# A change to a kernel

A Trainium2 kernel in raw Bass. Each change is traced through the code before it is run; then its result is given, and at the end why.

## The inputs

From the reference program:

~~~python
kernel_name = 'mk_gnn_preln_d4_gnn_r64_5a35c5'
~~~

The reference program's inputs, by name, type and shape:

~~~text
x: float32 [10000, 512]
src: int32 [5000]
dst: int32 [5000]
edge_attr_128: float32 [5000, 128]
edge_type_8: int32 [5000]
edge_weight: float32 [5000]
L0_gnn_W1: float32 [640, 1280]
L0_gnn_b1: float32 [1280]
L0_gnn_W2: float32 [1280, 1280]
L0_gnn_b2: float32 [1280]
L0_gnn_W3: float32 [1792, 640]
L0_gnn_b3: float32 [640]
L0_gnn_W4: float32 [640, 512]
L0_gnn_b4: float32 [512]
L1_gnn_W: float32 [512, 512]
L1_gnn_a_src: float32 [8, 64]
L1_gnn_a_dst: float32 [8, 64]
L1_gnn_et_emb: float32 [8, 8]
L1_gnn_ln_gamma: float32 [512]
L1_gnn_ln_beta: float32 [512]
L2_gnn_W: float32 [512, 512]
L2_gnn_b: float32 [512]
L3_gnn_W_gcn: float32 [512, 128]
L3_gnn_b_gcn: float32 [128]
L3_gnn_W_fc: float32 [512, 128]
L3_gnn_b_fc: float32 [512]
~~~

## The kernel

This version passes the check below. Parts that the changes do not touch are left out, as marked.

~~~python
import concourse.bass as bass
from concourse import mybir
from contextlib import ExitStack
F32 = mybir.dt.float32
F32R = mybir.dt.float32r
I32 = mybir.dt.int32
U32 = mybir.dt.uint32
U16 = mybir.dt.uint16
ALU = mybir.AluOpType
ACT = mybir.ActivationFunctionType
P = 128
NODES = 10000
# ... lines 13 to 24 left out
GROUP = 4
NEW = P - 1
ET = 40
EG = ET // GROUP
ER = EG // 2
NT = 80
NG = NT // GROUP
NR = NG // 2
ROWS_E = ET * P
ROWS_N = NT * P
ROWS_T = ROWS_E + ET
# ... lines 36 to 74 left out
    def sem(self, name):
        self.sems.append(self.nc.alloc_semaphore(name))
        return self.sems[-1]
# ... lines 78 to 87 left out
def split_on_act(act, raw, hi, loaded, count, hi_done):
    act.wait_ge(loaded, count)
# ... lines 90 to 93 left out
def three(pe, out, a, b, first, last):
# ... lines 95 to 97 left out
    return pe.matmul(out, al, bh, start=False, stop=last)
def prepare(nc, core, a, keep, l0):
    sem = core.sem
# ... lines 101 to 111 left out
    with ExitStack() as st:
# ... lines 113 to 117 left out
        last = sb("last", [P, ET])
# ... lines 119 to 146 left out
        def blocks(engine, body):
            with engine.Fori(0, KH // 2 - 1) as it:
# ... lines 149 to 152 left out
        with nc.Block() as block:
# ... lines 154 to 224 left out
            def _(dve):
# ... lines 226 to 241 left out
                step(dve.tensor_tensor(last[:, :], dst_i[:, :], nxt_i[:, :], ALU.not_equal))
                step(dve.tensor_tensor(val[:, :], last[:, :], slot_i[:, :], ALU.mult))
# ... lines 244 to 247 left out
                step(dve.tensor_tensor(val2[:, :], last[:, :], move[:, :], ALU.mult))
# ... lines 249 to 293 left out
                with dve.Fori(0, KH // 2 - 1) as it:
# ... lines 295 to 361 left out
def layer0_edges(nc, core, a, keep, l0, T0):
    sem = core.sem
    idx_staged, go = sem("b_idx"), sem("b_go")
    x_loaded = [sem("b_x0"), sem("b_x1")]
    attr_loaded = [sem("b_attr0"), sem("b_attr1")]
    dve_init = sem("b_init")
    ln_step, var_ready, std_ready, norm_ready, h_ready = (sem("b_" + n) for n in ("lnstep", "var", "std", "norm", "h"))
# ... lines 369 to 376 left out
    with ExitStack() as st:
# ... lines 378 to 397 left out
        with nc.Block() as block:
            @block.gpsimd
            def _(pool):
                with pool.Fori(0, ER + 1) as r:
# ... lines 402 to 405 left out
                    for i in range(2 * GROUP):
                        pool.indirect_dma_start(X[:, i // GROUP, i % GROUP, :], None, a["x"][:, :],
                                                bass.IndirectOffsetOnAxis(idx[:, i:i + 1], 0),
                                                bounds_check=NODES - 1, oob_is_err=False).then_inc(x_loaded[i // GROUP], 16)
                    pool.wait_ge(x_loaded[0], r * 64 + 64)
                    pool.wait_ge(x_loaded[1], r * 64 + 64)
                    pool.sem_inc(go, 1)
            @block.sync
            def _(sp):
                for b in range(2):
                    sp.dma_start(attr[:, b, :, :], a["attr_win"][:, b, :, :]).then_inc(attr_loaded[b], 16)
                with sp.Fori(0, ER) as r:
# ... lines 418 to 425 left out
                for b in range(2):
                    sp.wait_ge(attr_loaded[b], 16 * (ER + 1))
            @block.scalar
            def _(act):
# ... lines 430 to 433 left out
                def norm_rows(first):
                    for i in (first, first + 1):
                        xi = X[:, i // GROUP, i % GROUP, :]
                        relu_norm(act, xi, xi, stt, i).then_inc(h_ready, 1)
                def norm(r):
# ... lines 439 to 460 left out
                def edge_rows(r, t):
                    nr, nb, during, last = turn_plan(r, t)
# ... lines 463 to 474 left out
                    transposed(nr, nb, last)
                act.wait_ge(dve_init, 4)
                norm(0)
                transposed(0, 0, range(KI))
                with act.Fori(0, ER) as r:
# ... lines 480 to 495 left out
            def _(dve):
# ... lines 497 to 501 left out
                def norm(r):
                    dve.wait_ge(x_loaded[0], r * 64 + 64)
                    dve.wait_ge(x_loaded[1], r * 64 + 64)
# ... lines 505 to 530 left out
                def edge_rows(r, t):
                    nr, nb, during, last = turn_plan(r, t)
# ... lines 533 to 545 left out
                    transposed(nr, nb, last)
                norm(0)
                transposed(0, 0, range(KI))
                with dve.Fori(0, ER) as r:
# ... lines 550 to 554 left out
                    for m in range(KH):
# ... lines 556 to 559 left out
                        if m == 4:
                            norm(r + 1)
# ... lines 562 to 565 left out
            def _(pe):
                def transpose(r, b, chunks):
                    for c in chunks:
                        k = 5 * b + c
                        if c == 0:
                            pe.wait_ge(h_ready, r * 8 + (4 * b + 4))
# ... lines 572 to 588 left out
                def second(r, b, j):
                    t = 4 * b + j
                    nr, nb, during, last = turn_plan(r, t)
# ... lines 592 to 603 left out
                    transpose(nr, nb, last)
# ... lines 605 to 616 left out
                with pe.Fori(0, ER) as r:
# ... lines 618 to 629 left out
def layer0_nodes(nc, core, a, keep, T0, x1):
    sem = core.sem
    w3_loaded, w_loaded, w_hi, w_lo, init = sem("c_w3"), sem("c_w"), sem("c_whi"), sem("c_wlo"), sem("c_init")
    x_loaded = [sem("c_x0"), sem("c_x1")]
# ... lines 634 to 636 left out
    ln_step, var_ready, std_ready, norm_ready, h_ready = (sem("c_" + n) for n in ("lnstep", "var", "std", "norm", "h"))
# ... lines 638 to 642 left out
    GT = 2 * GROUP
    with ExitStack() as st:
# ... lines 645 to 662 left out
        with nc.Block() as block:
            @block.sync
            def _(sp):
                def load(g, b):
                    sp.dma_start(X[:, b, :, :], group_rows(a["x"], g, F)).then_inc(x_loaded[b], 16)
# ... lines 668 to 686 left out
                with sp.Fori(0, NR - 2) as r:
# ... lines 688 to 695 left out
                for r in (NR - 2, NR - 1):
                    sp.wait_ge(tp_ready, r * TPR + 2 * KF)
                    for b in range(2):
                        if r == NR - 1:
                            load(b, b)
                        elif b:
                            load_last(X, b, x_loaded)
# ... lines 703 to 712 left out
                for b in range(2):
                    sp.wait_ge(stored[b], 16 * NR)
                    sp.wait_ge(x_loaded[b], 16 * (NR + 1) + 32 * b)
            @block.gpsimd
            def _(pool):
# ... lines 718 to 721 left out
                def round_(r, late):
                    pool.tensor_copy(idx[:, :], keep["slot"][:, bass.ds(r * GT, GT)]).then_inc(idx_staged, 1)
                    pool.wait_ge(idx_staged, r + 1)
                    pool.wait_ge(u_out, r * (2 * GT) + 4)
                    pool.sem_inc(go, 1)
                    for i in range(GT):
                        pool.indirect_dma_start(G[:, i // GROUP, i % GROUP, :], None, T0[:, :],
                                                bass.IndirectOffsetOnAxis(idx[:, i:i + 1], 0),
                                                bounds_check=ROWS_E - 1, oob_is_err=False).then_inc(run_loaded[i // GROUP], 16)
                    for b in range(2):
                        pool.wait_ge(res_loaded[b], r * 16 + (16 + late * b))
                        pool.tensor_tensor(XB[:, b, :, :], XB[:, b, :, :], over(b4[:, :].unsqueeze(1), [P, GROUP, F]),
                                           ALU.add).then_inc(res_ready, 1)
                    for b in range(2):
                        pool.wait_ge(run_loaded[b], r * 64 + 64)
                    pool.sem_inc(go, 1)
                with pool.Fori(0, NR - 1) as r:
                    round_(r, 0)
                round_(NR - 1, 32)
            @block.scalar
            def _(act):
# ... lines 743 to 746 left out
                def norm_rows(first):
                    for i in (first, first + 1):
                        x = X[:, i // GROUP, i % GROUP, :]
                        relu_norm(act, x, x, stt, i).then_inc(h_ready, 1)
# ... lines 751 to 767 left out
                with act.Fori(0, NR) as r:
# ... lines 769 to 778 left out
            def _(dve):
                def stats(r, late, first):
                    if first % GROUP == 0:
                        b = first // GROUP
                        dve.wait_ge(x_loaded[b], r * 16 + (16 + late * b))
# ... lines 784 to 820 left out
                def round_(r, late):
                    for j in range(GROUP):
                        add_run(r, 0, j)
                    for j in range(GROUP):
                        add_run(r, 1, j)
                        hidden(r, 0, Z_SLOT[j])
                        stats(r + 1, late, 2 * j)
                    for j in range(GROUP):
                        if j == 0:
                            scale(r + 1)
                        add_residual(r, 0, j)
                        hidden(r, 1, Z_SLOT[j])
                    for j in range(GROUP):
                        add_residual(r, 1, j)
                        turned_rows(r + 1, (2 * j, 2 * j + 1))
# ... lines 836 to 841 left out
                with dve.Fori(0, NR - 2) as r:
                    round_(r, 0)
                for r in (NR - 2, NR - 1):
                    round_(r, 32)
            @block.tensor
            def _(pe):
# ... lines 848 to 852 left out
                def turn_rows(r, chunks):
                    for k in chunks:
                        b, c = k // KF, k % KF
                        if c == 0:
                            pe.wait_ge(h_ready, r * GT + (GROUP * b + GROUP))
# ... lines 858 to 889 left out
                with pe.Fori(0, NR) as r:
# ... lines 891 to 901 left out
def layer1_messages(nc, core, a, keep, x1, msg, logit):
    sem = core.sem
# ... lines 904 to 906 left out
    x_loaded = [sem("d_x0"), sem("d_x1")]
    ln_step, var_ready, std_ready, norm_ready, h_ready = (sem("d_" + n) for n in ("lnstep", "var", "std", "norm", "h"))
# ... lines 909 to 913 left out
    with ExitStack() as st:
# ... lines 915 to 931 left out
        with nc.Block() as block:
# ... lines 933 to 943 left out
            def _(pool):
                pool.memset(diag[:, :, :, :], 0.0).then_inc(diag_set, 1)
                def gather(g, b, before, turned):
                    pool.wait_ge(x_loaded[b], before)
# ... lines 948 to 954 left out
                    for i in range(2 * GROUP):
                        pool.indirect_dma_start(X[:, b, i // GROUP, i % GROUP, :], None, x1[:, :],
                                                bass.IndirectOffsetOnAxis(idx[:, b, i:i + 1], 0),
                                                bounds_check=ROWS_N - 1, oob_is_err=False).then_inc(x_loaded[b], 16)
# ... lines 959 to 961 left out
                with pool.Fori(0, ER) as r:
                    gather(r * 2 + 1, 1, r * 128, r * 16)
                    gather(r * 2 + 2, 0, r * 128 + 128, r * 16 + 8)
                pool.wait_ge(x_loaded[0], 128 * (ER + 1))
                pool.wait_ge(x_loaded[1], 128 * ER)
                pool.sem_inc(go, 1)
            @block.scalar
            def _(act):
# ... lines 970 to 973 left out
                def norm_rows(g, b, q, rows):
                    act.wait_ge(norm_ready, g * 2 + (q + 1))
                    for j in rows:
                        x = X[:, b, q, j, :]
                        relu_norm(act, x, x, stt, GROUP * q + j).then_inc(h_ready, 1)
# ... lines 979 to 998 left out
                with act.Fori(0, ER) as r:
# ... lines 1000 to 1021 left out
            def _(dve):
                def stats(b, q, loaded):
                    if q == 0:
                        dve.wait_ge(x_loaded[b], loaded)
# ... lines 1026 to 1067 left out
                with dve.Fori(0, ER) as r:
# ... lines 1069 to 1084 left out
            def _(pe):
# ... lines 1086 to 1095 left out
                def turn(g, b, q, chunks):
                    pe.wait_ge(h_ready, g * 8 + (GROUP * q + GROUP))
# ... lines 1098 to 1117 left out
                with pe.Fori(0, ER) as r:
# ... lines 1119 to 1143 left out
def layer1_softmax(nc, core, a, keep, logit, match):
    sem = core.sem
    loaded, same_ready, turned, flat, fwd_done, bwd_done, shifted, exped, back, out_done = (
        sem("s_" + n) for n in ("loaded", "same", "turned", "flat", "fwd", "bwd", "shift", "exp", "back", "out"))
    built = sem("s_built")
    with ExitStack() as st:
# ... lines 1150 to 1157 left out
        with nc.Block() as block:
            @block.sync
            def _(sp):
                sp.dma_start(ids[:, :], a["dst_flat"].broadcast_to([HEADS, ROWS_E])).then_inc(loaded, 16)
# ... lines 1162 to 1181 left out
            def _(dve):
# ... lines 1183 to 1188 left out
                dve.wait_ge(loaded, 16)
# ... lines 1190 to 1199 left out
def layer1_sums(nc, core, a, keep, msg, prob, match, T1):
    sem = core.sem
    init, weighed, y_hi, y_lo, sum_ready, row_ready = (sem("e_" + n) for n in ("init", "weighed", "yhi", "ylo", "sum", "row"))
# ... lines 1203 to 1206 left out
    with ExitStack() as st:
# ... lines 1208 to 1217 left out
        with nc.Block() as block:
            @block.sync
            def _(sp):
                with sp.Fori(0, EG) as g:
# ... lines 1222 to 1229 left out
            def _(act):
                with act.Fori(0, EG) as g:
# ... lines 1232 to 1237 left out
            def _(pool):
                pool.wait_ge(init, 1)
                with pool.Fori(0, EG) as g:
                    for j in range(GROUP):
                        t = g * GROUP + j
                        pool.wait_ge(y_lo, t + 1)
# ... lines 1244 to 1250 left out
            def _(dve):
# ... lines 1252 to 1254 left out
                def split(g, j):
                    dve.wait_ge(y_hi, g * GROUP + (j + 1))
                    dve.tensor_tensor(Yl[:, j, :], Y[:, j, 0, :], Yh[:, j, :].bitcast(F32), ALU.subtract).then_inc(y_lo, 1)
# ... lines 1258 to 1271 left out
                def group(g, last):
                    for j in range(GROUP):
                        if j < GROUP - 2:
                            split(g, j + 2)
                        elif not last:
# ... lines 1277 to 1280 left out
                with dve.Fori(0, EG - 1) as g:
# ... lines 1282 to 1287 left out
            def _(pe):
                pe.sem_inc(y_lo, GROUP)
# ... lines 1290 to 1294 left out
                for g in range(EG):
                    for j in range(GROUP):
                        t = g * GROUP + j
                        pe.wait_ge(y_lo, t + (1 + GROUP))
# ... lines 1299 to 1314 left out
def layer1_nodes(nc, core, a, keep, x1, T1, x2):
    sem = core.sem
    w_loaded, init, idx_staged, go = sem("n_w"), sem("n_init"), sem("n_idx"), sem("n_go")
    x_loaded = [sem("n_x0"), sem("n_x1")]
    run_loaded = [sem("n_g0"), sem("n_g1")]
    ln_step, var_ready, std_ready, norm_ready, h_ready = (sem("n_" + n) for n in ("lnstep", "var", "std", "norm", "h"))
    ln2_step, var2_ready, std2_ready, norm2_ready, n_ready = (sem("n2_" + n) for n in ("lnstep", "var", "std", "norm", "n"))
    res_ready, added, times_gamma, out_ready = sem("n_res"), sem("n_added"), sem("n_gamma"), sem("n_out")
    stored = sem("n_stored")
    GT = 2 * GROUP
    with ExitStack() as st:
# ... lines 1326 to 1333 left out
        def rounds(engine, body):
            with engine.Fori(0, NR // 2 - 1) as q:
# ... lines 1336 to 1341 left out
        with nc.Block() as block:
            @block.sync
            def _(sp):
                sp.dma_start(gamma[:, :], a["L1_gnn_ln_gamma"].rearrange("(o n) -> o n", o=1).broadcast_to([P, F])).then_inc(w_loaded, 16)
                sp.dma_start(beta[:, :], a["L1_gnn_ln_beta"].rearrange("(o n) -> o n", o=1).broadcast_to([P, F])).then_inc(w_loaded, 16)
                def load(q, rb):
                    for b in range(2):
                        sp.dma_start(X[:, rb, b, :, :], group_rows(x1, q * 4 + (2 * rb + b), F)).then_inc(x_loaded[rb], 16)
# ... lines 1350 to 1360 left out
            def _(pool):
# ... lines 1362 to 1364 left out
                def gather(q, rb):
# ... lines 1366 to 1369 left out
                    for i in range(GT):
                        pool.indirect_dma_start(G[:, rb, i // GROUP, i % GROUP, :], None, T1[:, :],
                                                bass.IndirectOffsetOnAxis(idx[:, i:i + 1], 0),
                                                bounds_check=ROWS_T - 1, oob_is_err=False).then_inc(run_loaded[rb], 16)
                    pool.wait_ge(run_loaded[rb], q * 128 + 128)
                    pool.sem_inc(go, 1)
                def body(q, rb, one_more, two_more):
                    r = q * 2 + rb
                    pool.wait_ge(h_ready, r * GT + GT)
# ... lines 1379 to 1389 left out
            def _(act):
                def norm1(q, rb):
# ... lines 1392 to 1396 left out
                    for i in range(GT):
                        relu_norm(act, H[:, i // GROUP, i % GROUP, :], X[:, rb, i // GROUP, i % GROUP, :], one, i).then_inc(h_ready, 1)
# ... lines 1399 to 1412 left out
            def _(dve):
                dve.wait_ge(w_loaded, 32)
                def stats1(q, rb, rows):
                    if 0 in rows:
                        dve.wait_ge(x_loaded[rb], q * 32 + 32)
# ... lines 1418 to 1429 left out
                def body(q, rb, one_more, two_more):
# ... lines 1431 to 1433 left out
                    for i in range(GT + 1):
                        if i < GT:
                            dve.wait_ge(h_ready, r * GT + (i + 1))
# ... lines 1437 to 1450 left out
                        stats1(*nxt, (2,))
                    dve.wait_ge(std2_ready, r + 1)
                    layer_norm_scale(dve, two, ln2_step, r * 9 + 9, norm2_ready)
                    if one_more:
                        stats1(*nxt, (3, 4, 5, 6, 7))
                        mean1(*nxt)
                    dve.wait_ge(stored, r * 32)
                    dve.tensor_copy(O[:, :, :, F:XW].rearrange("p b j c -> p (b j) c"),
                                    over(keep["dis"][:, bass.ds(r * GT, GT)].unsqueeze(2), [P, GT, XW - F])).then_inc(times_gamma, 1)
                    for i in range(GT + 1):
                        if i < GT:
                            dve.wait_ge(n_ready, r * GT + (i + 1))
                            dve.tensor_tensor(sums[i], sums[i], gamma[:, :], ALU.mult).then_inc(times_gamma, 1)
                        if i == GT - 1 and one_more:
                            scale1(*nxt)
                        if i:
                            if (i - 1) % GROUP == 0:
                                dve.wait_ge(res_ready, r * 2 + ((i - 1) // GROUP + 1))
                            dve.wait_ge(times_gamma, r * 9 + (i + 1))
                            dve.tensor_tensor(O[:, (i - 1) // GROUP, (i - 1) % GROUP, 0:F], sums[i - 1],
                                              X[:, rb, (i - 1) // GROUP, (i - 1) % GROUP, :], ALU.add).then_inc(out_ready, 1)
                stats1(0, 0, range(GT))
                mean1(0, 0)
                scale1(0, 0)
                rounds(dve, body)
# ... lines 1476 to 1482 stand in the diff
    stored = [sem(f"f_st{b}") for b in range(GROUP)]
    RS = 2
    GT = 2 * GROUP
    W = XW
    HW = W // 2
    with ExitStack() as st:
        sb = lambda n, s, d=F32: core.sb(st, "f_" + n, s, d)
        X = sb("X", [P, ET, XW])
        stt = core.stats(st, "f")
        zeros = sb("zeros", [P, HW])
        heads = sb("heads", [P, ET, ET], F32R)
        Yh, Yl = sb("Yh", [P, GROUP, W], F32R), sb("Yl", [P, GROUP, W], F32R)
        T = sb("T", [P, GROUP, W])
        s = core.ps(st, "f_s_ps", [P, 2 * RS, 512])
        c = core.ps(st, "f_c_ps", [P, 2, 512])
        def tile(r, i, width=F):
            return X[:, bass.ds(r * GT + i, 1), 0:width].rearrange("p o f -> p (o f)")
        with nc.Block() as block:
            @block.sync
            def _(sp):
                with sp.Fori(0, EG) as g:
                    for j in range(GROUP):
                        for h in range(2):
                            sp.wait_ge(t_out[h], g * GROUP + (j + 1 + RS))
                        sp.dma_start(T2[bass.ds((g * GROUP + j) * P, P), :], T[:, j, 0:F + 2]).then_inc(stored[j], 16)
                for h in range(2):
                    sp.wait_ge(t_out[h], ET + 1 + RS)
                sp.dma_start(T2[ROWS_E:ROWS_T, :], T[0:ET, 0, 0:F + 2]).then_inc(stored[0], 16)
                for j in range(GROUP):
                    sp.wait_ge(stored[j], 16 * EG + (16 if j == 0 else 0))
# ... lines 1513 to 1524 stand in the diff
                    relu_norm(act, tile(r, i), tile(r, i), stt, i).then_inc(h_ready, 1)
                def root(r):
                    act.wait_ge(var_ready, r * GT + GT)
                    layer_norm_std(act, stt, keep["eps"]).then_inc(std_ready, 1)
                    act.wait_ge(norm_ready, r + 1)
                def split(r, i):
                    act.wait_ge(h_ready, r * GT + (i + 1))
                    act.wait_ge(masked, r + (i // GT + 1))
                    act.wait_ge(row_ready, r * GT + (i + 1))
                    act.copy(Yh[:, i % GROUP, :], tile(r, i, W)).then_inc(y_hi, 1)
                def out(r, i):
                    j = i % GROUP
                    act.wait_ge(sum_ready, r * GT + (i + 1))
                    act.wait_ge(stored[j], r * 32 + 16 * (i // GROUP))
                    act.copy(T[:, j, HW:W], s[:, 2 * (i % RS) + 1, 0:HW]).then_inc(t_out[1], 1)
                def round_(r, last):
                    for i in range(GT):
                        if not (last and i >= GT - 2):
                            split(r, i + 2)
                        out(r, i)
                        if i >= GROUP and not last:
                            if i == GROUP:
                                root(r + 1)
                            norm_row(r + 1, 2 * i - GT)
                            norm_row(r + 1, 2 * i - GT + 1)
# ... lines 1550 to 1553 left out
                split(0, 1)
                with act.Fori(0, ER - 1) as r:
                    round_(r, False)
                round_(ER - 1, True)
                act.wait_ge(row_ready, ET + GROUP + 1)
                act.wait_ge(stored[0], 16 * EG)
                act.copy(T[0:ET, 0, HW:W], c[0:ET, 1, 0:HW]).then_inc(t_out[1], 1)
            @block.vector
            def _(dve):
                dve.memset(zeros[:, :], 0.0).then_inc(init, 1)
                head_matrix(dve, keep, heads).then_inc(init, 1)
                def stats(r, i):
                    dve.bn_stats(stt["raw"][:, i, :], tile(r, i)).then_inc(ln_step, 1)
                def scale(r):
                    ends = X[:, bass.ds(r * GT, GT), F:XW]
                    own = X[0:1, bass.ds(r * GT, GT), F:XW]
                    dve.tensor_scalar(own, own, 0.0, None, ALU.mult).then_inc(masked, 1)
                    dve.wait_ge(ln_step, r * 10 + GT)
                    dve.sem_inc(stt["go"], 1)
                    for i in range(GT):
                        dve.bn_aggr(stt["mv"][:, i, :], stt["raw"][:, i, :]).then_inc(var_ready, 1)
                    dve.wait_ge(masked, r + 1)
                    dve.wait_ge(std_ready, r + 1)
                    layer_norm_scale(dve, stt, ln_step, r * 10 + 9, norm_ready, ends[:, :, 0])
                def split(r, i):
# ... lines 1579 to 1591 stand in the diff
                            split(r, i + 2)
                        dve.wait_ge(sum_ready, r * GT + (i + 1))
                        dve.wait_ge(stored[j], r * 32 + 16 * (i // GROUP))
# ... lines 1595 to 1610 stand in the diff
            @block.tensor
            def _(pe):
                pe.sem_inc(t_out[0], RS)
                pe.sem_inc(t_out[1], RS)
                pe.sem_inc(row_ready, GROUP)
                pe.wait_ge(init, 2)
                for h in range(2):
                    pe.matmul(c[0:ET, h, 0:HW], zeros[:, 0:ET], zeros[:, :], start=True, stop=False)
                for r in range(ER):
                    for i in range(GT):
                        j, b = i % GROUP, i % RS
                        t = r * GT + i
                        pe.wait_ge(y_lo, t + 1)
                        for h in range(2):
                            pe.wait_ge(t_out[h], t + 1)
                        own = match[:, t, :]
                        head = heads[:, t, :]
                        for h in range(2):
                            w = slice(HW * h, HW * h + HW)
                            pe.matmul(s[:, 2 * b + h, 0:HW], own, Yh[:, j, w], start=True, stop=False)
                            mm = pe.matmul(s[:, 2 * b + h, 0:HW], own, Yl[:, j, w], start=False, stop=True)
                        mm.then_inc(sum_ready, 1)
                        for h in range(2):
                            w = slice(HW * h, HW * h + HW)
                            pe.matmul(c[0:ET, h, 0:HW], head, Yh[:, j, w], start=False, stop=False)
# ... lines 1636 to 1640 left out
def layer2_nodes(nc, core, a, keep, x2, T2, x3):
    sem = core.sem
    w_loaded, w_hi, w_lo, init = sem("g_w"), sem("g_whi"), sem("g_wlo"), sem("g_init")
    idx_staged, go = sem("g_idx"), sem("g_go")
    RING = 4
    x_loaded = [sem(f"g_x{u}") for u in range(RING)]
    run_loaded, stored = ([sem(f"g_{n}{b}") for b in range(2)] for n in ("run", "st"))
    ln_step, var_ready, std_ready, norm_ready, h_ready = (sem("g_" + n) for n in ("lnstep", "var", "std", "norm", "h"))
# ... lines 1649 to 1652 left out
    with ExitStack() as st:
# ... lines 1654 to 1668 left out
        def groups(engine, body):
            with engine.Fori(0, NG // RING - 1) as it:
# ... lines 1671 to 1678 left out
        with nc.Block() as block:
            @block.sync
            def _(sp):
                def load(it, u):
                    sp.dma_start(X[:, u, :, :], group_rows(x2, it * RING + u, XW)).then_inc(x_loaded[u], 16)
# ... lines 1684 to 1699 left out
            def _(pool):
                pool.memset(G[:, :, :, :], 0.0).then_inc(init, 1)
                pool.wait_ge(init, 1)
                def gather(it, u):
# ... lines 1704 to 1711 left out
                    for j in range(GROUP):
                        pool.indirect_dma_start(G[:, b, j, :], None, T2[:, :],
                                                bass.IndirectOffsetOnAxis(idx[:, b, j:j + 1], 0),
                                                bounds_check=ROWS_T - 1, oob_is_err=False).then_inc(run_loaded[b], 16)
# ... lines 1716 to 1728 left out
            def _(act):
# ... lines 1730 to 1733 left out
                def norm_rows(it, u, rows):
# ... lines 1735 to 1737 left out
                    for j in rows:
                        relu_norm(act, H[:, u % 2, j, :], X[:, u, j, 0:F], stt, GROUP * (u % 2) + j).then_inc(h_ready, 1)
# ... lines 1740 to 1747 left out
                def body(it, u):
                    nxt = (it, u + 1) if u < 3 else (it + 1, 0)
                    two = (it, u + 2) if u < 2 else (it + 1, u - 2)
                    turn, norm = there(it, u, 1), there(it, u, 2)
                    if turn:
                        turned(*nxt, 0)
                    if norm:
# ... lines 1755 to 1758 left out
                    if norm:
                        norm_rows(*two, (0, 1))
                    relu(it, u, 1)
                    if norm:
# ... lines 1763 to 1766 left out
                    if norm:
# ... lines 1768 to 1778 left out
            def _(dve):
                def stats(it, u):
                    dve.wait_ge(x_loaded[u], it * 16 + 16)
# ... lines 1782 to 1804 left out
                def add_runs(it, u, rows):
                    for j in rows:
                        h = H[:, u % 2, j, :]
                        dve.wait_ge(h_ready, it * 16 + (4 * u + j + 1))
# ... lines 1809 to 1822 left out
                def body(it, u):
                    nxt = (it, u + 1) if u < 3 else (it + 1, 0)
                    two = (it, u + 2) if u < 2 else (it + 1, u - 2)
                    turn, norm = there(it, u, 1), there(it, u, 2)
                    if norm:
# ... lines 1828 to 1831 left out
                    if norm:
# ... lines 1833 to 1836 left out
                    if norm:
# ... lines 1838 to 1843 left out
                    if norm:
# ... lines 1845 to 1862 left out
                        mm = pe.transpose(tp[:, c % 2, j * P:(j + 1) * P], H[:, u % 2, j, c * P:(c + 1) * P], keep["ident"][:, :])
                    mm.then_inc(tp_ready, 1)
                def product(it, u, j):
                    pe.wait_ge(biased, it * 16 + (4 * u + j + 1))
                    for c in range(KF):
                        if j == 0:
                            pe.wait_ge(tp_free, it * 16 + (4 * u + c + 1 + 2))
                        mm = three(pe, o[:, j, :], (hTh[:, u % 2, c, j * P:(j + 1) * P], hTl[:, u % 2, c, j * P:(j + 1) * P]),
                                   (Wh[:, c, :], Wl[:, c, :]), c == 0, c == KF - 1)
                    mm.then_inc(o_ready, 1)
                def body(it, u):
                    nxt = (it, u + 1) if u < 3 else (it + 1, 0)
                    for j in range(GROUP):
                        product(it, u, j)
                        if there(it, u, 1):
                            for c in ((0,), (1,), (2, 3), ())[j]:
                                turn(*nxt, c)
                pe.sem_inc(tp_free, 2)
                pe.sem_inc(biased, GROUP)
                pe.sem_inc(out_ready, GROUP)
                for c in range(KF):
                    turn(0, 0, c)
                pe.wait_ge(w_lo, 1)
                groups(pe, body)
def layer3_edges(nc, core, a, keep, x3, match, T3):
# ... lines 1888 to 1894 stand in the diff
    y_read = sem("h_yread")
    sum_ready, rows_done, row_hi, row_lo = (sem("h_" + n) for n in ("sum", "rows", "rowhi", "rowlo"))
    sum_hi, sum_lo, z_ready, z_out = sem("h_sumhi"), sem("h_sumlo"), sem("h_z"), sem("h_zout")
    stored = [sem(f"h_st{b}") for b in range(GROUP)]
    D = FE
    GP = GROUP * P
    with ExitStack() as st:
        sb = lambda n, s, d=F32: core.sb(st, "h_" + n, s, d)
        X = sb("X", [P, ET, F])
        H = sb("H", [P, 2, GROUP, F])
        stt = core.stats(st, "h")
        hTh, hTl = sb("hTh", [P, KF, GP], F32R), sb("hTl", [P, KF, GP], F32R)
        Wraw, Wh, Wl = sb("Wraw", [P, KF, D]), sb("Wh", [P, KF, D], F32R), sb("Wl", [P, KF, D], F32R)
        Wf, Wfh, Wfl = sb("Wf", [P, F]), sb("Wfh", [P, F], F32R), sb("Wfl", [P, F], F32R)
        bg, bgw = sb("bg", [P, 1]), sb("bgw", [P, P])
        bf, const = sb("bf", [P, F]), sb("const", [P, F])
        M = sb("M", [P, GP])
        Y = sb("Y", [P, GROUP, D])
        zeros = sb("zeros", [P, P])
        heads = sb("heads", [P, ET, ET], F32R)
        Ch, Cl = sb("Ch", [P, ET], F32R), sb("Cl", [P, ET], F32R)
        Sh, Sl = sb("Sh", [P, GP], F32R), sb("Sl", [P, GP], F32R)
        Z = sb("Z", [P, GROUP, F])
        tp = core.ps(st, "h_tp_ps", [P, 2, 512])
        m = core.ps(st, "h_m_ps", [P, 512])
        y = core.ps(st, "h_y_ps", [P, 512])
        sT = core.ps(st, "h_s_ps", [P, 512])
        cT = core.ps(st, "h_c_ps", [P, 512])
        z = core.ps(st, "h_z_ps", [P, 2, 512])
        def both(b):
            return slice(GROUP * b, GROUP * b + GROUP)
        def rounds(engine, body):
            with engine.Fori(0, ER - 1) as r:
                for b in range(2):
                    body(r * 2 + b, b, True, True)
            body(EG - 2, 0, True, False)
            body(EG - 1, 1, False, False)
        with nc.Block() as block:
            @block.sync
            def _(sp):
                sp.dma_start(Wraw[:, :, :], a["L3_gnn_W_gcn"].rearrange("(k p) n -> p k n", p=P)).then_inc(w_loaded, 16)
                sp.dma_start(Wf[:, :], a["WfT"]).then_inc(w_loaded, 16)
                sp.dma_start(bg[:, :], a["L3_gnn_b_gcn"].rearrange("(p o) -> p o", o=1)).then_inc(w_loaded, 16)
                sp.dma_start(bf[:, :], a["L3_gnn_b_fc"].rearrange("(o n) -> o n", o=1).broadcast_to([P, F])).then_inc(w_loaded, 16)
                with sp.Fori(0, EG) as g:
                    for j in range(GROUP):
                        sp.wait_ge(z_out, g * GROUP + (j + 1 + 2))
                        sp.dma_start(T3[bass.ds((g * GROUP + j) * P, P), :], Z[:, j, :]).then_inc(stored[j], 16)
                sp.wait_ge(z_out, ET + 1 + 2)
                sp.dma_start(T3[ROWS_E:ROWS_T, :], Z[0:ET, 0, :]).then_inc(stored[0], 16)
                for j in range(GROUP):
                    sp.wait_ge(stored[j], 16 * EG + (16 if j == 0 else 0))
# ... lines 1947 to 1958 stand in the diff
                    act.wait_ge(var_ready, g * 4 + 4)
                    act.activation(stt["std"][:, both(b)], stt["mv"][:, both(b), 1], ACT.Sqrt, bias=keep["eps"][:, 0:1]).then_inc(std_ready, 1)
                def norm_rows(g, b, rows):
                    act.wait_ge(norm_ready, g + 1)
                    for j in rows:
                        relu_norm(act, H[:, b, j, :], X[:, bass.ds(g * GROUP + j, 1), :].rearrange("p o f -> p (o f)"),
                                  stt, GROUP * b + j).then_inc(h_ready, 1)
                def turned(g, c):
                    act.wait_ge(m_ready, g)
                    act.wait_ge(tp_ready, g * 4 + (c + 1))
                    act.copy(hTh[:, c, :], tp[:, c % 2, :]).then_inc(hT_hi, 1)
                def messages(g):
                    act.wait_ge(m_ready, g + 1)
                    act.wait_ge(y_ready, g)
                    act.copy(M[:, :], m[:, :]).then_inc(m_out, 1)
                def body(g, b, turn, norm):
                    if turn:
                        for c in range(KF):
                            turned(g + 1, c)
                    act.wait_ge(sum_ready, g + 1)
                    act.wait_ge(z_ready, g * GROUP)
                    act.copy(Sh[:, :], sT[:, :]).then_inc(sum_hi, 1)
                    if norm:
                        root(g + 2, b)
                        norm_rows(g + 2, b, (0, 1))
                    if turn:
                        messages(g + 1)
                    if norm:
# ... lines 1987 to 1999 left out
            def _(dve):
                def stats(g, b, j):
                    dve.bn_stats(stt["raw"][:, GROUP * b + j, :], X[:, bass.ds(g * GROUP + j, 1), :].rearrange("p o f -> p (o f)")
                                 ).then_inc(ln_step, 1)
                def mean(g, b):
                    dve.wait_ge(ln_step, g * 5 + 4)
                    dve.sem_inc(stt["go"], 1)
                    for i in range(GROUP * b, GROUP * b + GROUP):
                        dve.bn_aggr(stt["mv"][:, i, :], stt["raw"][:, i, :]).then_inc(var_ready, 1)
                def scale(g, b):
                    n = both(b)
                    dve.wait_ge(std_ready, g + 1)
                    dve.reciprocal(stt["rstd"][:, n], stt["std"][:, n]).then_inc(ln_step, 1)
                    dve.wait_ge(ln_step, g * 5 + 5)
                    dve.scalar_tensor_tensor(out=stt["shift"][:, n], in0=stt["mv"][:, n, 0], scalar=-1.0, in1=stt["rstd"][:, n],
                                             op0=ALU.mult, op1=ALU.mult).then_inc(norm_ready, 1)
                def turned(g, c):
                    dve.wait_ge(hT_hi, g * 4 + (c + 1))
                    dve.tensor_tensor(hTl[:, c, :], tp[:, c % 2, :], hTh[:, c, :].bitcast(F32), ALU.subtract).then_inc(tp_free, 1)
                def weigh(g):
                    dve.wait_ge(y_ready, g + 1)
                    dve.wait_ge(y_read, g)
                    dve.tensor_tensor(Y[:, :, :], y[:, :].rearrange("p (j d) -> p j d", d=D),
                                      over(keep["wgt"][:, bass.ds(g * GROUP, GROUP)].unsqueeze(2), [P, GROUP, D]),
                                      ALU.mult).then_inc(y_out, 1)
                def out(g, j):
                    dve.wait_ge(z_ready, g * GROUP + (j + 1))
# ... lines 2027 to 2036 stand in the diff
                    if norm:
                        mean(g + 2, b)
                    dve.wait_ge(sum_hi, g + 1)
                    dve.tensor_tensor(Sl[:, :], sT[:, :], Sh[:, :].bitcast(F32), ALU.subtract).then_inc(sum_lo, 1)
                    if norm:
                        scale(g + 2, b)
                    out(g, 0)
                    out(g, 1)
                    if turn:
                        weigh(g + 1)
                    out(g, 2)
                    out(g, 3)
# ... lines 2049 to 2056 stand in the diff
                split_on_dve(dve, Wraw[:, :, :], Wh[:, :, :], Wl[:, :, :], w_hi, 1, w_lo)
                split_on_dve(dve, Wf[:, :], Wfh[:, :], Wfl[:, :], w_hi, 2, w_lo)
                dve.tensor_copy(bgw[:, :], over(bg[:, 0:1], [P, P])).then_inc(w_lo, 1)
                for c in range(KF):
                    turned(0, c)
                dve.wait_ge(const_ready, 1)
                dve.tensor_tensor(const[:, :], z[:, 0, :], bf[:, :], ALU.add).then_inc(const_out, 1)
                weigh(0)
                dve.wait_ge(const_out, 1)
                rounds(dve, body)
                dve.wait_ge(row_hi, 1)
                dve.tensor_tensor(Cl[:, :], cT[:, 0:ET], Ch[:, :].bitcast(F32), ALU.subtract).then_inc(row_lo, 1)
                dve.wait_ge(z_ready, ET + 1)
                dve.wait_ge(stored[0], 16 * EG)
                dve.tensor_tensor(Z[0:ET, 0, :], z[0:ET, 0, :], const[0:ET, :], ALU.add).then_inc(z_out, 1)
            @block.tensor
            def _(pe):
                def turn(g, b, c):
                    pe.wait_ge(h_ready, g * 4 + 4)
                    pe.wait_ge(tp_free, g * 4 + (c + 1))
                    for j in range(GROUP):
                        mm = pe.transpose(tp[:, c % 2, j * P:(j + 1) * P], H[:, b, j, c * P:(c + 1) * P], keep["ident"][:, :])
                    mm.then_inc(tp_ready, 1)
                def product(g):
                    pe.wait_ge(m_out, g)
# ... lines 2082 to 2095 left out
                def body(g, b, following, norm):
# ... lines 2097 to 2135 left out
def layer3_nodes(nc, core, a, keep, x3, T3, out):
    sem = core.sem
    w_loaded, wide, const_ready, const_out = sem("i_w"), sem("i_wide"), sem("i_const"), sem("i_constout")
    idx_staged, go, filled = sem("i_idx"), sem("i_go"), sem("i_fill")
    x_loaded, run_loaded, stored = ([sem(f"i_{n}{b}") for b in range(2)] for n in ("x", "g", "st"))
    out_ready = sem("i_out")
    with ExitStack() as st:
# ... lines 2143 to 2149 left out
        with nc.Block() as block:
            @block.sync
            def _(sp):
# ... lines 2153 to 2155 left out
                with sp.Fori(0, NR) as r:
                    for b in range(2):
                        sp.wait_ge(stored[b], r * 16)
                        sp.dma_start(X[:, b, :, :], group_rows(x3, r * 2 + b, F)).then_inc(x_loaded[b], 16)
            @block.gpsimd
            def _(pool):
                with pool.Fori(0, NR) as r:
                    for b in range(2):
# ... lines 2164 to 2170 left out
                        for i in range(GROUP):
                            pool.indirect_dma_start(G[:, b, i, :], None, T3[:, :], bass.IndirectOffsetOnAxis(idx[:, b, i:i + 1], 0),
                                                    bounds_check=ROWS_T - 1, oob_is_err=False).then_inc(run_loaded[b], 16)
            @block.scalar
            def _(act):
# ... lines 2176 to 2180 left out
                with act.Fori(0, NR - 1) as r:
# ... lines 2182 to 2195 left out
            def _(dve):
# ... lines 2197 to 2200 left out
                with dve.Fori(0, NR) as r:
                    for b in range(2):
                        dve.wait_ge(x_loaded[b], r * 16 + 16)
# ... lines 2204 to 2209 left out
def program(nc, a, out, stop_after=9):
    core = Core(nc)
    with core.whole:
# ... lines 2213 to 2222 left out
        def table(name, rows, width, last):
            return out if last == stop_after else nc.dram_tensor(name, (rows, width), F32).ap()
        T0 = table("T0", ROWS_E, IN, 1)
        x1 = table("x1", ROWS_N, F, 2)
        T1 = table("T1", ROWS_T, F, 3)
        x2 = table("x2", ROWS_N, XW, 4)
        T2 = table("T2", ROWS_T, F + 2, 5)
        x3 = table("x3", ROWS_N, F, 6)
# ... lines 2231 to 2263 left out
def lay_out(inputs, np):
# ... lines 2265 to 2278 left out
    after = np.concatenate([nxt[1:, :ET], nxt[1:2, 1:]])
    after[0] = dw[0]
# ... lines 2281 to 2283 left out
    count = windows(src, np, ET, ROWS_N, ROWS_N)
    count[0] = ROWS_N
# ... lines 2286 to 2308 left out
~~~

## The check

Each version is built for the chip and then run in the instruction-level simulator with its race detector on. The run must end, and the outputs must be finite and agree with the reference within bounds. A version can fail by a data race, a semaphore race, a deadlock, NaN or inf, wrong values, a read of memory that it has not written, or a refusal by the build. The simulator fills memory that was never written with NaN and refuses most reads of bytes that still belong to an earlier tile.

## Change 1, to the kernel above

~~~diff
--- before.py
+++ after.py
@@ -1476,7 +1476,7 @@
 def layer2_edges(nc, core, a, keep, x2, match, T2):
     sem = core.sem
     go = sem("f_go")
-    x_loaded = [sem("f_x0"), sem("f_x1")]
+    x_loaded = [sem(f"f_x{j}") for j in range(GROUP)]
     ln_step, var_ready, std_ready, norm_ready, h_ready = (sem("f_" + n) for n in ("lnstep", "var", "std", "norm", "h"))
     init, masked, y_hi, y_lo, sum_ready, row_ready = (sem("f_" + n) for n in ("init", "masked", "yhi", "ylo", "sum", "row"))
     t_out = [sem("f_o0"), sem("f_o1")]
@@ -1513,12 +1513,13 @@
             @block.gpsimd
             def _(pool):
                 for t in range(ET):
-                    r, i = t // GT, t % GT
-                    if i == 0 and r >= 2:
-                        pool.wait_ge(x_loaded[r % 2], 128 * (r // 2))
+                    if t >= 2 * GT:
+                        pool.wait_ge(y_lo, t - 2 * GT + 1)
+                    if t >= GROUP:
+                        pool.wait_ge(x_loaded[t % GROUP], 16 * (t // GROUP))
                         pool.sem_inc(go, 1)
                     pool.indirect_dma_start(X[:, t, :], None, x2[:, :], bass.IndirectOffsetOnAxis(keep["src"][:, t:t + 1], 0),
-                                            bounds_check=ROWS_N - 1, oob_is_err=False).then_inc(x_loaded[r % 2], 16)
+                                            bounds_check=ROWS_N - 1, oob_is_err=False).then_inc(x_loaded[t % GROUP], 16)
             @block.scalar
             def _(act):
                 def norm_row(r, i):
@@ -1579,13 +1580,15 @@
                     dve.wait_ge(y_hi, r * GT + (i + 1))
                     dve.tensor_tensor(Yl[:, i % GROUP, :], tile(r, i, W), Yh[:, i % GROUP, :].bitcast(F32),
                                       ALU.subtract).then_inc(y_lo, 1)
-                def round_(r, last, loaded):
+                def landed(r, b):
+                    for j in range(GROUP):
+                        dve.wait_ge(x_loaded[j], r * 32 + 16 * (b + 1))
+                def round_(r, last):
                     for i in range(GT):
                         j = i % GROUP
                         if i < GROUP and not last:
-                            if i == 0:
-                                for b in range(2):
-                                    dve.wait_ge(x_loaded[b], loaded[b])
+                            if i % 2 == 0:
+                                landed(r + 1, i // 2)
                             stats(r + 1, 2 * i)
                             stats(r + 1, 2 * i + 1)
                         if not (last and i >= GT - 2):
@@ -1595,16 +1598,16 @@
                         dve.tensor_copy(T[:, j, 0:HW], s[:, 2 * (i % RS), 0:HW]).then_inc(t_out[0], 1)
                         if i == GROUP - 1 and not last:
                             scale(r + 1)
-                dve.wait_ge(x_loaded[0], 128)
                 for i in range(GT):
+                    if i % GROUP == 0:
+                        landed(0, i // GROUP)
                     stats(0, i)
                 scale(0)
                 split(0, 0)
                 split(0, 1)
-                with dve.Fori(0, 2) as q:
-                    round_(q * 2, False, (q * 128 + 128, q * 128 + 128))
-                    round_(q * 2 + 1, False, (q * 128 + 256, q * 128 + 128))
-                round_(ER - 1, True, None)
+                with dve.Fori(0, ER - 1) as r:
+                    round_(r, False)
+                round_(ER - 1, True)
                 dve.wait_ge(row_ready, ET + GROUP + 1)
                 dve.wait_ge(stored[0], 16 * EG)
                 dve.tensor_copy(T[0:ET, 0, 0:HW], c[0:ET, 0, 0:HW]).then_inc(t_out[0], 1)
@@ -1888,7 +1891,7 @@
     sem = core.sem
     w_loaded, w_hi, w_lo, const_ready, const_out, init = (sem("h_" + n) for n in ("w", "whi", "wlo", "const", "constout", "init"))
     go = sem("h_go")
-    x_loaded = [sem("h_x0"), sem("h_x1")]
+    x_loaded = [sem(f"h_x{j}") for j in range(GROUP)]
     ln_step, var_ready, std_ready, norm_ready, h_ready = (sem("h_" + n) for n in ("lnstep", "var", "std", "norm", "h"))
     tp_ready, tp_free, hT_hi = sem("h_tp"), sem("h_tpfree"), sem("h_hThi")
     m_ready, m_out, y_ready, y_out = sem("h_m"), sem("h_mout"), sem("h_y"), sem("h_yout")
@@ -1947,12 +1950,13 @@
             @block.gpsimd
             def _(pool):
                 for t in range(ET):
-                    g, j = t // GROUP, t % GROUP
-                    if j == 0 and g >= 2:
-                        pool.wait_ge(x_loaded[g % 2], 64 * (g // 2))
+                    if t >= 3 * GROUP:
+                        pool.wait_ge(h_ready, t - 3 * GROUP + 1)
+                    if t >= GROUP:
+                        pool.wait_ge(x_loaded[t % GROUP], 16 * (t // GROUP))
                         pool.sem_inc(go, 1)
                     pool.indirect_dma_start(X[:, t, :], None, x3[:, :], bass.IndirectOffsetOnAxis(keep["src"][:, t:t + 1], 0),
-                                            bounds_check=ROWS_N - 1, oob_is_err=False).then_inc(x_loaded[g % 2], 16)
+                                            bounds_check=ROWS_N - 1, oob_is_err=False).then_inc(x_loaded[t % GROUP], 16)
             @block.scalar
             def _(act):
                 def root(g, b):
@@ -2027,10 +2031,9 @@
                     dve.wait_ge(stored[j], g * 16)
                     dve.tensor_tensor(Z[:, j, :], z[:, j % 2, :], const[:, :], ALU.add).then_inc(z_out, 1)
                 def body(g, b, turn, norm):
-                    if norm:
-                        dve.wait_ge(x_loaded[b], g * 32 + (128 - 32 * b))
                     for j in range(GROUP):
                         if norm:
+                            dve.wait_ge(x_loaded[j], g * 16 + 48)
                             stats(g + 2, b, j)
                         if turn:
                             turned(g + 1, j)
@@ -2049,8 +2052,8 @@
                 dve.memset(zeros[:, :], 0.0).then_inc(init, 1)
                 head_matrix(dve, keep, heads).then_inc(init, 1)
                 for g in range(2):
-                    dve.wait_ge(x_loaded[g], 64)
-                    for j in range(GROUP):
+                    for j in range(GROUP):
+                        dve.wait_ge(x_loaded[j], 16 * (g + 1))
                         stats(g, g, j)
                     mean(g, g)
                     scale(g, g)
~~~

### Trace

**Step 1. The hunks.**
- `layer2_edges`, semaphores: `x_loaded` goes from 2 to `GROUP` = 4 semaphores.
- `layer2_edges`, gpsimd: gathers of `X[:, t, :]` increment `x_loaded[t % 4]`. New waits on `y_lo` (t >= 16) and `x_loaded[t % 4]` (t >= 4), and `go` is incremented from t = 4.
- `layer2_edges`, vector: new `landed(r, b)`; `round_` loses its `loaded` argument and calls `landed` at i = 0 and i = 2.
- `layer2_edges`, vector tail: first-round waits become `landed`; a `Fori` of 2 trips of two rounds becomes `Fori(0, ER - 1)`, which is 4 trips.
- `layer3_edges`, semaphores: again 2 to 4.
- `layer3_edges`, gpsimd: waits on `h_ready` (t >= 12) and `x_loaded[t % 4]` (t >= 4).
- `layer3_edges`, vector `body`: per-row wait `x_loaded[j]`, `g * 16 + 48`.
- `layer3_edges`, vector prologue: per-row wait `16 * (g + 1)`.

**Step 2. New semaphores.** Each layer gains two, four in all, through `core.sem`. `self.sems.append(...)` records every semaphore, but the code that uses that list is left out. Whether semaphores return to the pool between layers cannot be seen, so the total against the 256 on the core, of which some are reserved, cannot be formed. This remains a small open risk.

**Step 3. Layer 2: can increments of two gathers mix on one semaphore?** Gather t is preceded by `pool.wait_ge(x_loaded[t % GROUP], 16 * (t // GROUP))`.
- t = 0..3: no wait, one gather on each semaphore.
- t = 4: waits for `x_loaded[0]` >= 16, which only gather 0 can supply.
- t = 20: waits for `x_loaded[0]` >= 80, from gathers 0, 4, 8, 12 and 16.
- t = 39: waits for `x_loaded[3]` >= 144, from nine gathers.

So at most one gather per semaphore is in flight. The Trainium skill says in its DMA page that a shared semaphore with two DMAs in flight can fill a count early, and that only the full 16 means the data landed. Here a value of 16(k+1) can come only from gathers 0..k of that residue, all complete. The hazard is shut out by the Pool wait itself.

**Step 4. Layer 2: do the Vector thresholds match?** `landed(r, b)` waits on all four for `r * 32 + 16 * (b + 1)`. The four tiles r*8 + 4b + j have t // 4 = 2r + b, so completion gives 16(2r + b + 1), the same number.
- Prologue: `landed(0, 0)` waits 16 and stats read tiles 0..3; at i = 4 `landed(0, 1)` waits 32, then tiles 4..7.
- `round_(0)`: i = 0 waits 48 (tiles 8..11), and stats 0..3 of round 1 follow at i = 0 and 1. i = 2 waits 64 (tiles 12..15), then stats 4..7.
- `round_(2)`: waits 112 and 128 for tiles 24..31.
- `round_(3)`: waits 144 and 160 for tiles 32..39.
- `round_(4, True)` has no stats and no wait.

`scale(r + 1)` at i = 3 writes row 0's end columns of all eight tiles, after both waits. ACT's `norm_row` follows through `norm_ready`, which the printed `root` waits for. The final value 160 is awaited on every semaphore, so no gather is left open at the end.

**Step 5. Layer 2: does the `y_lo` throttle close a cycle?** Printed increments of `y_lo` come only from `split` on Vector, one per tile; PE presets `t_out` and `row_ready`, not `y_lo`. Gather t needs `y_lo` >= t - 15.
- t = 16 needs 1: `split(0, 0)`, which needs round 0 only (gathers 0..7, unthrottled).
- `round_(0)` needs up to t = 15, which has no `y_lo` wait.
- `round_(r)`, i = 0: needs tiles to 8r + 11, so `y_lo` >= 8r - 4. Splits issued by then are 8r + 2.
- i = 2: needs tiles to 8r + 15, so `y_lo` >= 8r. Splits issued by then are 8r + 4.
- r = 3, i = 2: t = 39 needs 24; 28 have been issued.

Those splits are earlier Vector instructions and depend on ACT's `y_hi`, whose waits `h_ready`, `masked` and `row_ready` concern earlier rounds. No edge runs back to the waiting gather.

**Step 6. Layer 2: is the loop rewrite equal?** The old loop ran rounds 0..3 with q*2 and q*2 + 1; the new one runs r = 0..3, then `round_(4, True)`. No ring index in `round_` depends on r's parity: `j`, `i % RS` and `stored[j]` at `r * 32 + 16 * (i // GROUP)` use i and r alone. ACT already has the same loop form. `landed(r + 1, ...)` is an affine expression like `scale(r + 1)`. Every caller of `round_` on Vector now passes two arguments.

**Step 7. Layer 2: memory.** `X` is `[P, ET, XW]`, so each gather has its own tile and overwrites no reader's tile. Fewer gathers in flight cannot make a new overlap.

**Step 8. Layer 3: thresholds.** Tile t = 4g + j completes at `x_loaded[j]` = 16(g + 1). Prologue: 16 for g = 0, 32 for g = 1. `body(g)` reads group g + 2 and waits 16g + 48 = 16(g + 3), the exact count. g = 0 waits 48 for tiles 8..11; g = 4 waits 112; g = 7, the last with `norm`, waits 160 for tiles 36..39. Each `wait_ge` stands directly before its `stats(g + 2, b, j)`. Pool's same-residue wait keeps one gather per semaphore.

**Step 9. Layer 3: can `h_ready` stall?** Gather t needs `h_ready` >= t - 11.
- Groups 0..2 (t < 12) need none, so the prologue and `body(0)` are free.
- `body(1)` needs t = 12..15, `h_ready` >= 1..4: group 0 only.
- `body(g)` needs t to 4g + 11, `h_ready` >= 4g: groups 0..g - 1.

Before Vector enters `body(g)` it has passed `turned(g, ...)` in the previous body, which waits for `hT_hi`. ACT makes that after `tp_ready`, which PE raises after `h_ready` >= 4g + 4. The count therefore already exceeds the need. Some of ACT's opening lines are left out, but this chain is forced by printed waits.

**Step 10. Layer 3: memory and operands.** `X` is `[P, ET, F]` with one slot per tile; ACT writes to `H`, not `X`. Added instructions are waits and `sem_inc` only, kinds the same engines already use.

**Step 11. Weighing.** No cycle, mixed increment, early read or illegal operand was found. The riskiest new access is `stats(r + 1, 4)` after `landed(r + 1, 1)`, and it is closed by Pool's `wait_ge(x_loaded[t % GROUP], 16 * (t // GROUP))`, which makes each threshold unambiguous. The unseen semaphore budget is the residual doubt. The forecast is that the version will pass.

Verdict before the run: it passes the check (chance of passing: 90 in 100).

### Result

The version passed the check. It also gave the right result on a Trainium2 chip.

## Why change 1 passed

A near version failed with a semaphore race:

~~~text
SemaphoreRace: DVE (I-11948) waits for semaphore $107 h_x0 >= 64, which can be met by Pool (I-11562) (incremented it to 16), Pool (I-11565) (incremented it to 32), Pool (I-11568) (incremented it to 48), Pool (I-11571) (incremented it to 64) and also by Pool (I-11586) (incremented it to 80), Pool (I-11589) (incremented it to 96), Pool (I-11592) (incremented it to 112), Pool (I-11595) (incremented it to 128): on hardware the wait may pass after either.
~~~

From that version to this one (the hunks that bear on the fault; 4 others are left out):

~~~diff
--- before.py
+++ after.py
@@ -1889,5 +1892,5 @@
     w_loaded, w_hi, w_lo, const_ready, const_out, init = (sem("h_" + n) for n in ("w", "whi", "wlo", "const", "constout", "init"))
     go = sem("h_go")
-    x_loaded = [sem("h_x0"), sem("h_x1")]
+    x_loaded = [sem(f"h_x{j}") for j in range(GROUP)]
     ln_step, var_ready, std_ready, norm_ready, h_ready = (sem("h_" + n) for n in ("lnstep", "var", "std", "norm", "h"))
     tp_ready, tp_free, hT_hi = sem("h_tp"), sem("h_tpfree"), sem("h_hThi")
@@ -1948,10 +1951,11 @@
             def _(pool):
                 for t in range(ET):
-                    g = t // GROUP
                     if t >= 3 * GROUP:
                         pool.wait_ge(h_ready, t - 3 * GROUP + 1)
+                    if t >= GROUP:
+                        pool.wait_ge(x_loaded[t % GROUP], 16 * (t // GROUP))
                         pool.sem_inc(go, 1)
                     pool.indirect_dma_start(X[:, t, :], None, x3[:, :], bass.IndirectOffsetOnAxis(keep["src"][:, t:t + 1], 0),
-                                            bounds_check=ROWS_N - 1, oob_is_err=False).then_inc(x_loaded[g % 2], 16)
+                                            bounds_check=ROWS_N - 1, oob_is_err=False).then_inc(x_loaded[t % GROUP], 16)
             @block.scalar
             def _(act):
@@ -2028,8 +2032,7 @@
                     dve.tensor_tensor(Z[:, j, :], z[:, j % 2, :], const[:, :], ALU.add).then_inc(z_out, 1)
                 def body(g, b, turn, norm):
-                    if norm:
-                        dve.wait_ge(x_loaded[b], g * 32 + (128 - 32 * b))
                     for j in range(GROUP):
                         if norm:
+                            dve.wait_ge(x_loaded[j], g * 16 + 48)
                             stats(g + 2, b, j)
                         if turn:
@@ -2050,6 +2053,6 @@
                 head_matrix(dve, keep, heads).then_inc(init, 1)
                 for g in range(2):
-                    dve.wait_ge(x_loaded[g], 64)
-                    for j in range(GROUP):
+                    for j in range(GROUP):
+                        dve.wait_ge(x_loaded[j], 16 * (g + 1))
                         stats(g, g, j)
                     mean(g, g)
~~~

The riskiest place is a completion semaphore that serves many gathers. The rule comes from the Trainium skill's DMA page and from the message: with two DMAs in flight on one semaphore, a count can be reached before the earlier one has landed. Here `pool.wait_ge(x_loaded[t % GROUP], 16 * (t // GROUP))` precedes each gather from t = 4, so each of the four semaphores has one gather outstanding, and `dve.wait_ge(x_loaded[j], 16 * (g + 1))` has one meaning.

The near version shows what this prevents. In layer 3 it used `x_loaded[g % 2]`, and its only Pool wait began at `t >= 3 * GROUP`. Groups 0 and 2 both increment `h_x0`, and gathers 8 to 11 (by position likely I-11586 to I-11595) had no wait. They take the count to 80 to 128 in the message, beside group 0's 16 to 64, so `dve.wait_ge(x_loaded[g], 64)` could be met by either.

The kernel before the change was protected by `pool.wait_ge(x_loaded[g % 2], 64 * (g // 2))`. The near version's other 4 hunks are left out, so its layer 2 cannot be judged here; the message names only `h_x0` of layer 3.

The trace in hindsight. The forecast was right. Steps 3 and 8 decided it: the same-residue Pool wait leaves one gather per semaphore, and the thresholds 16(g + 1) and 16g + 48 match the gathers counted. Recounted: t = 39 waits for 144, nine gathers; `body(7)` waits for 160; `y_lo` for t = 39 is 24 against 28 splits issued; `body(g)` needs `h_ready` of 4g. Step 2 rested on left-out lines for the semaphore budget, and the result settles that doubt: the build accepted four more. Step 9 noted ACT's missing opening lines, but its chain used printed waits; the passing run shows no stall.

To carry over. When a throttle on gathers is moved from their completion semaphore to a consumer's semaphore, check the first gathers that the new throttle leaves free: where a wait counts only some of those that share a completion semaphore, the later ones must still be issued only after the counted ones have landed, or after that wait has passed.
